# A change to a kernel

A Trainium2 kernel in raw Bass. Each change is traced through the code before it is run; then its result is given, and at the end why.

## The inputs

From the reference program:

~~~python
kernel_name = 'mk_decoder_postln_d1_seqx_r8_5c6ec9'
~~~

The reference program's inputs, by name, type and shape:

~~~text
x: float32 [16, 64, 256]
ctx_1024: float32 [16, 64, 128]
L0_attn_Wq: float32 [256, 256]
L0_attn_Wk: float32 [256, 256]
L0_attn_Wv: float32 [256, 256]
L0_attn_Wo: float32 [256, 256]
L0_attn_Wbeta: float32 [256, 16]
L0_attn_ln_w: float32 [16, 16]
L0_attn_ln_b: float32 [16, 16]
L0_attn_Wg1: float32 [256, 16]
L0_attn_Wg2: float32 [16, 256]
L0_attn_norm_w: float32 [256]
L0_xattn_Wq: float32 [256, 2048]
L0_xattn_Wk: float32 [128, 2048]
L0_xattn_Wv: float32 [128, 2048]
L0_xattn_Wo: float32 [2048, 256]
L0_xattn_gq: float32 [128]
L0_xattn_gk: float32 [128]
L0_ffn_w_gate_up: float32 [1408, 256]
L0_ffn_w_down: float32 [256, 704]
~~~

## The kernel

This version passes the check below. Parts that the changes do not touch are left out, as marked.

~~~python
from contextlib import ExitStack
import concourse.bass as bass
from concourse import mybir
F32 = mybir.dt.float32
BF16 = mybir.dt.bfloat16
ALU = mybir.AluOpType
ACT = mybir.ActivationFunctionType
AX = mybir.AxisListType
P = 128
B, T, D = 16, 64, 256
H, DH, C = 16, 16, 16
NCH = T // C
KT = D // P
XH, XD, CD = 16, 128, 128
FF = 704
NT = B * T // P
CW = KT * B * C
G = KT * B
# ... lines 19 to 22 left out
ROUND = 12582912.0
TTT_EPS, RMS_EPS, LN_EPS, Q_EPS = 1e-6, 1e-5, 1e-5, 1e-8
# ... lines 25 to 31 stand in the diff
    with stack:
        slab_words = 53200
        stack.enter_context(nc.sbuf_tensor("slab", [P, slab_words], F32))
        base = nc.sbuf_base - slab_words * 4
        cursor = [0]
        at_of = {}
        def place(name, words, dtype=F32, parts=P, over=None):
            n = words if dtype == F32 else words * 2
            if over:
                at_of[name] = at_of[over]
                return nc.alloc_sbuf_tensor_at(name, [parts, n], dtype, offset=base + at_of[over] * 4)
            at_of[name] = cursor[0]
            t = nc.alloc_sbuf_tensor_at(name, [parts, n], dtype, offset=base + cursor[0] * 4)
            cursor[0] += (words + 7) // 8 * 8
            assert cursor[0] <= slab_words, (name, cursor[0])
            return t
# ... lines 48 to 51 left out
        tri = place("tri", C)
        eps_t = place("eps_t", 8)
        mhalf = place("mhalf", 16)
# ... lines 55 to 61 stand in the diff
        s2 = place("s2", D)
        wo = place("wo", KT * D)
        ogt = place("ogt", KT * B * T)
        kt_at = cursor[0]
        kt = place("kt", XH * B * T)
        after_kt = cursor[0]
        cursor[0] = kt_at
# ... lines 69 to 73 left out
        assert cursor[0] <= kt_at + 6 * XH * P
        cursor[0] = kt_at + 6 * XH * P
# ... lines 76 to 81 stand in the diff
        ak = place("ak", G * (C + 32), over="ctx2")
        ttt_at = cursor[0]
        kq = place("kq", NCH * G * 2 * C)
# ... lines 85 to 91 stand in the diff
        qbR = place("qbR", NCH * CW)
        sgR = place("sgR", NCH * CW)
        negeta = place("negeta", NCH * G)
# ... lines 95 to 109 left out
        prelim_end = cursor[0]
        cursor[0] = chain_at
# ... lines 112 to 119 left out
        m12 = place("m12", 2 * G)
        m1, m2 = m12[:, 0:G], m12[:, G:2 * G]
# ... lines 122 to 127 stand in the diff
        winv = place("winv", 16)
        ksq = place("ksq", 2 * BANK)
        cursor[0] = at_of["wR"]
        rr = place("rr", D)
        assert cursor[0] <= chain_at
        cursor[0] = chain_at
        qt = place("qt", XH * P)
        pr = place("pr", 2 * XH * T)
# ... lines 136 to 140 left out
        xq = place("xq", D // 2, BF16)
        xqt = place("xqt", KT * P // 2, BF16)
        hqt = place("hqt", NK2 * P // 2, BF16)
        rkb = place("rkb", 2 * XH * T)
        pt, x2, st6, mv, rstd, am, inv, sx, sh, qf, yd, x3 = late.values()
        cursor[0] = at_of["kq"] + NT * D
        x1t = place("x1t", 2 * KT * P)
# ... lines 148 to 154 stand in the diff
        for n, at in enumerate((at_of["pR"], at_of["qbR"], at_of["sgR"], at_of["pR"] + KT * BANK)):
            cursor[0] = at
            xwq.append(place("xwq%d" % n, KT * BANK))
        cursor[0] = at_of["qbR"] + KT * BANK
        us = place("us", FF)
        assert cursor[0] <= at_of["sgR"]
# ... lines 161 to 166 stand in the diff
        def bank(n, w=BANK, at=0):
# ... lines 168 to 173 stand in the diff
                sems[name] = stack.enter_context(nc.semaphore(name))
            return sems[name]
        def groups(ap, w):
            return ap.rearrange("p (g w) -> p g w", w=w)
        def spread(ap, n, w):
            return ap.rearrange("p (g o) -> p g o", o=1).broadcast_to([P, n, w])
# ... lines 180 to 193 left out
        for kind, by in (("k", "dve"), ("q", "act"), ("v", "dve")):
# ... lines 195 to 197 left out
        for half in range(2):
# ... lines 199 to 216 left out
        def emptied_by(n):
            by = jobs[n][2]
            return sem("prep_" + by), sum(1 for j in jobs[:n + 1] if j[2] == by)
# ... lines 220 to 233 stand in the diff
            by = turns[at][3]
            return sem("turn_" + by), sum(1 for t in turns[:at + 1] if t[3] == by)
# ... lines 236 to 247 stand in the diff
            def load(dst, src, name):
                sp.dma_start(dst, src).then_inc(sem("ld_" + name), 16)
# ... lines 250 to 258 left out
            for t, v in ((wR, ln_w.rearrange("h e -> (h e)")), (bR, ln_b.rearrange("h e -> (h e)"))):
                for j in range(4):
# ... lines 261 to 268 stand in the diff
            load(gks[:, 0:1], gk.rearrange("(p o) -> p o", o=1), "gain")
# ... lines 270 to 273 left out
            def roots_to_rows(half):
                sp.wait_ge(sem("k_rooted"), half + 1)
                krow = (krow0, krow1)[half]
                for odd in range(2):
                    at = 64 * half + 32 * odd
                    sp.dma_start(kroot[half].rearrange("b (r o) t -> o r b t", o=2)[odd],
                                 krow[at:at + XH // 2, :].rearrange("p (b t) -> p b t", t=T)).then_inc(sem("k_rows_out"), 16)
                sp.wait_ge(sem("k_rows_out"), 32 * (half + 1))
                sp.dma_start(kinv[:, half * T:(half + 1) * T], kroot[half].rearrange("b h t -> (b h) t")).then_inc(sem("k_roots_in"), 16)
            def scales_out(half):
                sp.wait_ge(sem("k_inverted"), half + 1)
                sp.dma_start(kscale[half * B // 2:(half + 1) * B // 2, :].rearrange("b (h t) -> (b h) t", t=T),
                             kinv[:, half * T:(half + 1) * T]).then_inc(sem("k_scales_out"), 16)
            def scale_rows(i):
                sp.wait_ge(sem("k_scales_out"), 16 * (i // 4 + 1))
                if i >= 2:
                    sp.wait_ge(sem("s_read"), i - 1)
                for b2 in range(2):
                    sp.dma_start(rkb[b2 * T:(b2 + 1) * T, (i % 2) * XH * T:(i % 2 + 1) * XH * T],
                                 kscale[2 * i + b2:2 * i + b2 + 1, :].broadcast_to([T, XH * T])).then_inc(sem("ld_rkb%d" % (i % 2)), 16)
# ... lines 294 to 316 stand in the diff
                    t = i - 3
                    sp.wait_ge(sem("x3_ready"), t + 1)
# ... lines 319 to 324 stand in the diff
        def _(pe):
            mm = nc.tensor.matmul
            def wait(pair):
                pe.wait_ge(*pair)
            def open_job(kind, *key):
                n = index_of[(kind, key)]
                if n >= 8:
                    wait(emptied_by(n - 8))
# ... lines 333 to 365 left out
            for hh in range(KT):
# ... lines 367 to 373 stand in the diff
                    b = n * 8 + t
                    last = nc.tensor.transpose(bank(bk, T, t * T), ctx2[0:T, b * CD:(b + 1) * CD], ident[0:T, 0:T])
# ... lines 376 to 390 left out
            for n in range(4):
# ... lines 392 to 394 left out
                lo, hi = (0, 6) if part == 0 else (6, NW1)
# ... lines 396 to 421 left out
            def key_sum(n):
                half, h = n // XH, n % XH
                rows = slice(64 * half + 32 * (h % 2), 64 * half + 32 * (h % 2) + 32)
                pe.wait_ge(sem("k_squared"), n + 1)
# ... lines 426 to 443 stand in the diff
                        yield g, j, slice(32 * j, 32 * j + 32)
# ... lines 445 to 471 left out
            wait(emptied_by(max(n for n in range(len(jobs)) if n % 8 == 4)))
            scores_ttt(0, 0)
# ... lines 474 to 501 stand in the diff
                    wait(turn_emptied(*turns[at - 2][:3]))
                return 6 + at % 2
            def turn_done(ins):
                ins.then_inc(sem("turn_done"), 1)
            def q_quarter(i, qn):
                n = 4 * i + qn
                if qn == 0:
                    pe.wait_ge(sem("tp_evac"), tp_of[("x1t", i, 0)] + 1)
# ... lines 510 to 520 left out
                    pe.wait_ge(sem("tp_evac"), n - 1)
                return 2 + n % 2
            def q_transpose(i, n):
                pe.wait_ge(sem("q_evac"), 4 * i + n + 1)
                bk = open_tp("qt", i, n)
                for t in range(4):
                    last = nc.tensor.transpose(bank(bk, P, t * P), qtok[:, (n % 2) * BANK + t * P:(n % 2) * BANK + (t + 1) * P], ident[:, :])
                last.then_inc(sem("tp_done"), 1)
            def p_transpose(i):
                pe.wait_ge(sem("p_ready"), i + 1)
                for n in range(2):
                    bk = open_tp("pt", i, n)
                    for t in range(4):
                        col = (i % 2) * XH * T + (n * 4 + t) * P
                        last = nc.tensor.transpose(bank(bk, P, t * P), pr[:, col:col + P], ident[:, :])
                    last.then_inc(sem("tp_done"), 1)
            def scores(i):
                pe.wait_ge(sem("tp_evac"), tp_of[("qt", i, 3)] + 1)
                if i >= 1:
                    pe.wait_ge(sem("s_read"), i)
                for h in range(XH):
                    for b2 in range(2):
                        last = mm(ps[b2 * T:(b2 + 1) * T, 4 * BANK + h * T:4 * BANK + (h + 1) * T],
# ... lines 544 to 569 stand in the diff
                o = bank(bk).bitcast(BF16)
                for k in range(KT):
                    last = nc.tensor.transpose(o[:, k * P:(k + 1) * P], xq[:, k * P:(k + 1) * P], ident_b[:, :])
                last.then_inc(sem("tp_done"), 1)
            def gate_up(i, pieces):
                pe.wait_ge(sem("tp_evac"), tp_of[("xqt", i, 0)] + 1)
# ... lines 576 to 583 left out
                pe.wait_ge(sem("hq_ready"), i + 1)
# ... lines 585 to 589 left out
                last.then_inc(sem("tp_done"), 1)
            def ffn_down(i):
                pe.wait_ge(sem("tp_evac"), tp_of[("hqt", i, 0)] + 1)
# ... lines 593 to 597 left out
            def ttt_out(i):
                bk = open_turn("wo", i)
                for k in range(KT):
                    last = mm(bank(bk, D), ogt[:, k * B * T + i * P:k * B * T + (i + 1) * P], wo[:, k * D:(k + 1) * D],
                              start=k == 0, stop=k == KT - 1)
                turn_done(last)
            def x1_transpose(i):
                pe.wait_ge(sem("x1_ready"), i + 1)
                bk = open_tp("x1t", i, 0)
                for k in range(KT):
                    last = nc.tensor.transpose(bank(bk, P, k * P), xn[:, i * D + k * P:i * D + (k + 1) * P], ident[:, :])
                last.then_inc(sem("tp_done"), 1)
# ... lines 610 to 615 stand in the diff
                    q_quarter(i, 0)
                if last3:
# ... lines 618 to 660 stand in the diff
            act.wait_ge(sem("wg2_zero"), 1)
# ... lines 662 to 709 left out
            for n in range(4):
                bk = job_at("w1t", n)
                k, part = n // 2, n % 2
                lo, hi = (0, 6) if part == 0 else (6, NW1)
# ... lines 714 to 737 left out
            for k in range(KT):
                A(wo[:, k * D:(k + 1) * D], wo[:, k * D:(k + 1) * D], ACT.Copy, scale=nwc[:, k:k + 1]).then_inc(sem("wo_scaled"), 1)
            A(gks[:, 1:2], gks[:, 0:1], ACT.Copy, scale=gqs[:, 0:1]).then_inc(sem("gains"), 1)
            act.wait_ge(sem("gains"), 1)
            act.wait_ge(sem("consts"), 2)
            def key_roots(half):
                act.wait_ge(sem("k_summed"), (half + 1) * XH)
# ... lines 745 to 763 stand in the diff
            def state_root(c, h):
                own = slice(h * B, (h + 1) * B)
                root_of(vs[:, own], sdc[:, own], "vs_ready", 2 * (c - 1) + h + 1, "sd_ready")
            def output_square(c):
                act.wait_ge(sem("qh_read"), 2 * c + 2)
                A(osq[:, :], qhR[:, :], ACT.Square).then_inc(sem("o_squared"), 1)
            def gated_square(c):
                act.wait_ge(sem("og_ready"), c + 1)
# ... lines 772 to 805 stand in the diff
                return 6 + at % 2
            def freed(ins):
                ins.then_inc(sem("turn_act"), 1)
            def q_quarter(i, qn):
# ... lines 810 to 813 left out
                if n >= 2:
                    j, m = (i, qn - 2) if qn >= 2 else (i - 1, qn + 2)
                    act.wait_ge(sem("tp_done"), tp_of[("qt", j, m)] + 1)
                if qn == 0 and i >= 1:
                    act.wait_ge(sem("rq_ready"), i)
# ... lines 819 to 822 left out
            def tp_out(kind, i, n=0):
                at = tp_of[(kind, i, n)]
                src = bank(2 + at % 2)
                act.wait_ge(sem("tp_done"), at + 1)
# ... lines 827 to 838 left out
                else:
                    if i >= 2:
# ... lines 841 to 858 stand in the diff
                        .then_inc(sem("sg_ready"), 1)
            for i, cur, prev, last2, last3, nxt, nxt2 in pipeline():
                if cur:
# ... lines 862 to 897 stand in the diff
            steps = [0]
            def step(ins):
                steps[0] += 1
                ins.then_inc(sem("dve_step"), 1)
                dve.wait_ge(sem("dve_step"), steps[0])
# ... lines 903 to 1067 left out
            for c in range(NCH):
# ... lines 1069 to 1077 left out
                    output_sums(2 * c - 1)
                    output_inverse(2 * c - 1)
# ... lines 1080 to 1086 stand in the diff
                    output_sums(2 * c)
                after_own_terms(c, 1)
# ... lines 1089 to 1104 left out
            def turn(kind, i, n=0):
                at = turn_of[(kind, i, n)]
                dve.wait_ge(sem("turn_done"), at + 1)
                return 6 + at % 2
            def freed(ins, kind, i, n=0):
                ins.then_inc(sem("turn_dve"), 1)
                dve.wait_ge(*turn_emptied(kind, i, n))
            norms = [0]
            def norm_stats(src):
                step(V.bn_stats(st6[:, 0:6], src))
                V.bn_aggr(mv[:, 0:2], st6[:, 0:6]).then_inc(sem("var_ready"), 1)
                norms[0] += 1
            def norm_apply(dst, src):
                dve.wait_ge(sem("rstd_ready"), norms[0])
                return V.tensor_scalar(dst, src, mv[:, 0:1], rstd[:, 0:1], ALU.subtract, ALU.mult)
            def quantise(dst, src, scale_to):
                step(V.tensor_reduce(am[:, 0:1], src, AX.X, ALU.max, apply_absolute_value=True))
                step(V.tensor_scalar(scale_to, am[:, 0:1], 1.0 / 127.0, Q_EPS, ALU.mult, ALU.max))
                step(V.reciprocal(inv[:, 0:1], scale_to))
                step(V.tensor_scalar(dst[0], src, inv[:, 0:1], ROUND, ALU.mult, ALU.add))
# ... lines 1125 to 1134 stand in the diff
                dve.wait_ge(sem("x3_ready"), t + 1)
            dve.wait_ge(sem("ld_x"), 64)
            for i, cur, prev, last2, last3, nxt, nxt2 in pipeline():
# ... lines 1138 to 1171 stand in the diff
                    dve.wait_ge(sem("s_read"), i + 1)
                    step(V.tensor_reduce(mx[:, :], groups(z, T), AX.X, ALU.max))
                    V.tensor_tensor(groups(z, T), groups(z, T), spread(mx[:, :], XH, T), ALU.subtract).then_inc(sem("s_shifted"), 1)
                    if i == 0:
# ... lines 1176 to 1202 stand in the diff
            steps = [0]
            def step(ins):
                steps[0] += 1
                ins.then_inc(sem("pool_step"), 1)
                pool.wait_ge(sem("pool_step"), steps[0])
            GP.memset(wg2[:, :], 0.0).then_inc(sem("wg2_zero"), 1)
# ... lines 1209 to 1272 left out
            GP.tensor_tensor(qbR[:, own], qbR[:, own], sgR[:, own], ALU.mult).then_inc(sem("out_terms"), 1)
            pool.wait_ge(sem("out_terms"), 1)
            GP.tensor_tensor(chunk4(sgR[:, own]), chunk4(sgR[:, own]), per_feature(wR[:, :]), ALU.mult).then_inc(sem("out_terms"), 1)
# ... lines 1276 to 1279 left out
            def inverse_root():
                norms[0] += 1
                pool.wait_ge(sem("var_ready"), norms[0])
                step(GP.tensor_scalar(rstd[:, 1:2], mv[:, 1:2], LN_EPS, None, ALU.add))
# ... lines 1284 to 1306 stand in the diff
_OUTS = [((B, T, D), 'float32')]
def kernel(**inputs):
# ... lines 1309 to 1314 left out
    for name in _INS:
        a = _np.ascontiguousarray(inputs[name])
        arrays[f"in_{name}_dram"] = a
        args.append(nc.dram_tensor(f"in_{name}_dram", a.shape, _mybir.dt.from_np(a.dtype), kind="ExternalInput").ap())
    for i, (shape, dtype) in enumerate(_OUTS):
        dt = _mybir.dt.from_np(_np.dtype(dtype))
        args.append(nc.dram_tensor(f"out_{i}_dram", shape, dt, kind="ExternalOutput").ap())
# ... lines 1322 to 1325 left out
~~~

## The check

Each version is built for the chip and then run in the instruction-level simulator with its race detector on. The run must end, and the outputs must be finite and agree with the reference within bounds. A version can fail by a data race, a semaphore race, a deadlock, NaN or inf, wrong values, a read of memory that it has not written, or a refusal by the build. The simulator fills memory that was never written with NaN and refuses most reads of bytes that still belong to an earlier tile.

## Change 1, to the kernel above

~~~diff
--- before.py
+++ after.py
@@ -25,7 +25,15 @@
 BANK = 512
 GW = 2 * C + 32
 NKU = 2 * XH
-KEY_PLACES = [(2, 1, 2, 2, 1), (1, 2, 1, 1, 2, 1), (1, 2, 1, 1, 2, 1), (1, 2, 3, 2)]
+NVU = 4 * B
+NLATE = 20
+NVS = NVU - NLATE
+FILLS = ([u for n in range(XH) for u in (("key", n), ("row", n))]
+         + [u for n in range(12) for u in (("key", XH + n), ("row", XH + 2 * n), ("row", XH + 2 * n + 1))]
+         + [("row", n) for n in range(XH + 24, NVS)] + [("key", n) for n in range(NKU - 4, NKU)])
+FILL_PLACES = [(0, 2, 1, 2, 2, 1, 1), (1, 3, 2, 2, 5, 2, 1), (1, 3, 2, 2, 5, 2, 1), (1, 5, 0, 4, 5, 2, 18)]
+LATE_PLACES = {-2: 4, -1: 4, 0: 12}
+assert len(FILLS) == sum(map(sum, FILL_PLACES)) and sum(LATE_PLACES.values()) == NLATE
 def decoder_block(nc, x, ctx_in, Wq, Wk, Wv, Wo, Wbeta, ln_w, ln_b, Wg1, Wg2, norm_w,
                   XWq, XWk, XWv, XWo, gq, gk, w1_in, w2_in, out):
     stack = ExitStack()
@@ -55,7 +63,9 @@
         gqs = place("gqs", 8)
         gks = place("gks", 8)
         ctx2 = place("ctx2", B * CD)
+        rvb0 = place("rvb0", XH // 2 * D, over="ctx2")
         mvo = place("mvo", XH * D)
+        rva = place("rva", XH * D, over="mvo")
         w1t = place("w1t", KT * FF, BF16)
         w2t = place("w2t", NK2 * D // 2, BF16)
         s1 = place("s1", 2 * FF)
@@ -76,6 +86,13 @@
         xt = place("xt", KT * B * T)
         xwvt = place("xwvt", XH * CD)
         assert cursor[0] <= after_kt
+        vst = []
+        for n in range(3):
+            cursor[0] = kt_at + ((4 + n) * XH + 12) * P
+            vst.append(place("vst%d" % n, BANK))
+        cursor[0] = at_of["ctx2"] + G * (C + 32)
+        vst.append(place("vst3", BANK))
+        assert cursor[0] <= at_of["mvo"]
         cursor[0] = after_kt - BANK
         krow0 = place("krow0", BANK)
         assert cursor[0] == after_kt
@@ -85,7 +102,6 @@
         xn = place("xn", NT * D, over="kq")
         xwk = place("xwk", XH * XD)
         ctxt = place("ctxt", B * T)
-        krow1 = place("krow1", BANK, over="ctxt")
         pR = place("pR", NCH * CW)
         onehot = place("onehot", 64)
         kinv = place("kinv", P)
@@ -122,6 +138,8 @@
         vs, sdc, rs, rn = (place(n, G) for n in ("vs", "sdc", "rs", "rn"))
         qhR, osq, oR = (place(n, CW) for n in ("qhR", "osq", "oR"))
         ovs, osd, ors = (place(n, G) for n in ("ovs", "osd", "ors"))
+        krow1 = place("krow1", BANK)
+        assert cursor[0] <= prelim_end
         cursor[0] = max(cursor[0], prelim_end)
         kb = place("kb", 2 * CW)
         wsc = place("wsc", 16)
@@ -148,7 +166,7 @@
         qtok = place("qtok", 2 * BANK)
         qjunk = place("qjunk", BANK)
         assert cursor[0] <= at_of["xwk"]
-        cxp = place("cxp", XH * P)
+        rvb1 = place("rvb1", XH // 2 * D)
         gs = place("gs", FF)
         assert cursor[0] <= at_of["pR"]
         xwq = []
@@ -161,6 +179,8 @@
         cursor[0] = at_of["sgR"] + KT * BANK
         sg = place("sg", FF)
         hq = place("hq", FF // 2, BF16)
+        late_st = [us[:, 0:BANK], sg[:, 0:BANK], pr[:, XH * T:XH * T + BANK], pr[:, XH * T + BANK:2 * XH * T]]
+        rows_of = [(rvb0[:, :], rvb1[:, :]), (rva[:, 0:XH // 2 * D], rva[:, XH // 2 * D:XH * D])]
         qraw_ss, rq, mx, sm, rsm = (place(n, XH) for n in ("qss", "rq", "mx", "sm", "rsm"))
         assert cursor[0] <= at_of["wR"]
         ps = stack.enter_context(nc.psum_tensor("ps", [P, 8 * BANK], F32))
@@ -168,6 +188,7 @@
             return ps[:, n * BANK + at:n * BANK + at + w]
         kroot = nc.dram_tensor("kroot", [2, B // 2, XH, T], F32).ap()
         kscale = nc.dram_tensor("kscale", [B, XH * T], F32).ap()
+        vrow = nc.dram_tensor("vrow", [B, P, XH // 2 * D], F32).ap()
         sems = {}
         def sem(name):
             if name not in sems:
@@ -220,14 +241,16 @@
         def pipeline():
             for i in range(-2, NT + 3):
                 yield i, 0 <= i < NT, 0 <= i - 1 < NT, 0 <= i - 2 < NT, 0 <= i - 3 < NT, 0 <= i + 1 < NT, 0 <= i + 2 < NT
+        def late_rows(i):
+            before = sum(n for j, n in LATE_PLACES.items() if j < i)
+            return range(before, before + LATE_PLACES.get(i, 0))
         turns = []
         for i, cur, prev, last2, last3, nxt, nxt2 in pipeline():
             turns += [("down", i - 3, 0, "dve")] * last3
-            turns += [("cp", i - 1, n, "act") for n in range(2)] * prev
+            turns += [("gu", i - 2, n, "dve") for n in range(4)] * last2
             turns += [("wo", i + 2, 0, "dve")] * nxt2
-            turns += [("cp", i - 1, n, "act") for n in range(2, 4)] * prev
-            turns += [("gu", i - 2, n, "dve") for n in range(4)] * last2
             turns += [("y", i - 1, 0, "dve")] * prev
+            turns += [("row", n, 0, "act") for n in late_rows(i)]
         turn_of = {t[:3]: n for n, t in enumerate(turns)}
         def turn_emptied(kind, i, n=0):
             at = turn_of[(kind, i, n)]
@@ -236,12 +259,19 @@
         tps = []
         for i, cur, prev, last2, last3, nxt, nxt2 in pipeline():
             tps += [("hqt", i - 3, 0)] * last3
+            tps += [("xqt", i - 2, 0)] * last2
+            tps += [("qt", i, 0), ("qt", i, 1), ("qt", i, 2)] * cur
             tps += [("pt", i - 1, 0), ("pt", i - 1, 1)] * prev
-            tps += [("qt", i, 0), ("qt", i, 1), ("qt", i, 2)] * cur
-            tps += [("xqt", i - 2, 0)] * last2
             tps += [("qt", i, 3)] * cur
             tps += [("x1t", i + 1, 0)] * nxt
         tp_of = {t: n for n, t in enumerate(tps)}
+        def fill_emptied(f):
+            kind, n = FILLS[f]
+            return sem("key_emptied" if kind == "key" else "row_staged"), n + 1
+        def rows_stored(n):
+            return sem("rows_stored%d" % (n % 4)), 16 * (n // 4 + 1)
+        def late_stored(n):
+            return sem("late_stored%d" % (n % 4)), 16 * (n // 4 + 1)
         block = stack.enter_context(nc.Block())
         @block.sync
         def _(sp):
@@ -261,8 +291,7 @@
                     src = v.rearrange("(o a j w) -> o j a w", o=1, j=4, w=32)[:, j]
                     load(t[32 * j:32 * j + 32, :].rearrange("p (a w) -> p a w", w=32), src.broadcast_to([32, KT, 32]), "vec")
             load(w2n[:, :].rearrange("p (k n) -> p k n", n=FF), w2_in.rearrange("(k p) n -> p k n", p=P), "w2")
-            for half in range(2):
-                load(ctx2[half * T:(half + 1) * T, :].rearrange("p (b c) -> p b c", c=CD), ctx_in.rearrange("b s c -> s b c"), "ctx")
+            load(ctx2[0:T, :].rearrange("p (b c) -> p b c", c=CD), ctx_in.rearrange("b s c -> s b c"), "ctx")
             load(xwv[:, :], XWv, "xwv")
             load(xwo[:, :].rearrange("p (h n) -> p h n", n=D), XWo.rearrange("(h p) n -> p h n", p=XD), "xwo")
             load(xwk[:, :], XWk, "xwk")
@@ -294,23 +323,56 @@
             def load_xwq(qn):
                 load(xwq[qn][:, :].rearrange("p (k n) -> p k n", k=KT),
                      XWq[:, qn * BANK:(qn + 1) * BANK].rearrange("(k p) n -> p k n", p=P), "xwq%d" % qn)
-            roots_to_rows(0)
+            def store_rows(lo, hi):
+                for n in range(lo, hi):
+                    sp.wait_ge(sem("row_staged"), n + 1)
+                    b, m = n // 4, n % 4
+                    sp.dma_start(vrow[b, :, m * BANK:(m + 1) * BANK], vst[n % 4][:, :]).then_inc(sem("rows_stored%d" % (n % 4)), 16)
+            def store_late(n):
+                sp.wait_ge(*turn_emptied("row", n))
+                b, m = (NVS + n) // 4, (NVS + n) % 4
+                sp.dma_start(vrow[b, :, m * BANK:(m + 1) * BANK], late_st[n % 4]).then_inc(sem("late_stored%d" % (n % 4)), 16)
+            def load_rows(t, b2):
+                b = 2 * t + b2
+                for n in range(4 * b, 4 * b + 4):
+                    if n < NVS:
+                        sp.wait_ge(*rows_stored(n))
+                    else:
+                        sp.wait_ge(*late_stored(n - NVS))
+                if t >= 2:
+                    sp.wait_ge(sem("turn_done"), turn_of[("y", t - 2, 0)] + 1)
+                sp.dma_start(rows_of[t % 2][b2], vrow[b]).then_inc(sem("ld_rows%d" % (t % 2)), 16)
+            store_rows(0, 13)
             sp.wait_ge(sem("mg_done"), 2 * 2)
             load_xwq(0)
             load_x()
-            scales_out(0)
+            store_rows(13, 17)
+            roots_to_rows(0)
+            store_rows(17, 24)
             sp.wait_ge(sem("og_ready"), 2)
             load_xwq(1)
             load_xwq(2)
-            roots_to_rows(1)
+            store_rows(24, 36)
+            scales_out(0)
+            store_rows(36, NVS)
             sp.wait_ge(sem("mg_done"), 2 * NCH)
             load_xwq(3)
+            sp.wait_ge(*rows_stored(NVS - 1))
+            load_rows(0, 0)
+            sp.wait_ge(sem("key_done"), NKU)
+            load_rows(0, 1)
             sp.wait_ge(sem("k_summed"), NKU)
             scale_rows(0)
-            for half in range(2):
-                load(ctx2[half * T:(half + 1) * T, :].rearrange("p (b c) -> p b c", c=CD), ctx_in.rearrange("b s c -> s b c"), "ctx")
             scale_rows(1)
+            roots_to_rows(1)
+            for n in range(0, 8):
+                store_late(n)
             scales_out(1)
+            for n in range(8, NLATE):
+                store_late(n)
+            sp.wait_ge(sem("turn_done"), turn_of[("row", NLATE - 1, 0)] + 1)
+            for b2 in range(2):
+                load_rows(1, b2)
             o = out.rearrange("b t d -> (b t) d")
             for i in range(NT + 3):
                 if i >= 3:
@@ -319,6 +381,9 @@
                     sp.dma_start(o[t * P:(t + 1) * P, :], x3[:, (t % 2) * D:(t % 2 + 1) * D]).then_inc(sem("stored%d" % (t % 2)), 16)
                 if i + 2 < NT:
                     scale_rows(i + 2)
+                if 2 <= i + 1 < NT:
+                    for b2 in range(2):
+                        load_rows(i + 1, b2)
             sp.wait_ge(sem("stored0"), 16 * (NT // 2))
             sp.wait_ge(sem("stored1"), 16 * (NT // 2))
         @block.tensor
@@ -367,7 +432,7 @@
                 for half in range(2):
                     bk = open_job("gate", hh, half)
                     done(mm(bank(bk), wg2[:, hh * P:(hh + 1) * P], bgt[:, half * BANK:(half + 1) * BANK], start=True, stop=True))
-            pe.wait_ge(sem("ld_ctx"), 32)
+            pe.wait_ge(sem("ld_ctx"), 16)
             for n in range(2):
                 bk = open_job("ctxt", n)
                 for t in range(8):
@@ -426,18 +491,28 @@
                 at = 31 - h // 2
                 mm(bank(5)[rows, :], onehot[:, at:at + 32], ksq[:, (n % 2) * BANK:(n % 2 + 1) * BANK],
                    start=h < 2, stop=h >= XH - 2).then_inc(sem("k_summed"), 1)
-            def key_unit(n):
-                if n == 0:
-                    pe.wait_ge(sem("ld_xwk"), 16)
-                if n < NKU:
+            def row_unit(bk, n):
+                b, m = n // 4, n % 4
+                for odd in range(2):
+                    last = mm(ps[odd * T:(odd + 1) * T, bk * BANK:(bk + 1) * BANK], ctxt[:, b * T:(b + 1) * T],
+                              mvo[:, :].rearrange("p (h n) -> p h n", n=D)[:, 4 * m + odd:4 * m + odd + 3:2], start=True, stop=True)
+                return last
+            def fill_unit(f):
+                kind, n = FILLS[f]
+                bk = 6 + f % 2
+                if f >= 2:
+                    wait(fill_emptied(f - 2))
+                if kind == "row":
+                    row_unit(bk, n).then_inc(sem("row_done"), 1)
+                else:
+                    if n == 0:
+                        pe.wait_ge(sem("ld_xwk"), 16)
                     half, h = n // XH, n % XH
-                    if n >= 2:
-                        pe.wait_ge(sem("key_emptied"), n - 1)
-                    mm(bank(6 + n % 2), xwk[:, h * XD:(h + 1) * XD], ctxt[:, half * BANK:(half + 1) * BANK], start=True, stop=True)\
+                    mm(bank(bk), xwk[:, h * XD:(h + 1) * XD], ctxt[:, half * BANK:(half + 1) * BANK], start=True, stop=True)\
                         .then_inc(sem("key_done"), 1)
-                if n >= 2 and n % 2 == 0:
-                    key_sum(n - 2)
-                    key_sum(n - 1)
+                    if n >= 2 and n % 2 == 0:
+                        key_sum(n - 2)
+                        key_sum(n - 1)
             def tiles(h):
                 for g in range(h * B, (h + 1) * B):
                     for j in range(4):
@@ -474,28 +549,28 @@
             scores_ttt(0, 1)
             for by in ("act", "dve"):
                 pe.wait_ge(sem("prep_" + by), sum(1 for j in jobs if j[2] == by))
-            units = iter(range(NKU + 1))
-            def keys(n):
+            units = iter(range(len(FILLS)))
+            def fills(n):
                 for _ in range(n):
-                    key_unit(next(units))
+                    fill_unit(next(units))
             for c in range(NCH):
-                places = iter(KEY_PLACES[c])
+                places = FILL_PLACES[c]
                 if c >= 1:
                     state_products(c, 0)
-                    keys(next(places))
+                    fills(places[0])
                     state_products(c, 1)
-                keys(next(places))
+                fills(places[1])
                 if c < NCH - 1:
                     scores_ttt(c + 1, 0)
-                    keys(next(places))
+                    fills(places[2])
                     scores_ttt(c + 1, 1)
-                keys(next(places))
+                fills(places[3])
                 own_terms(c, 0)
-                keys(next(places))
+                fills(places[4] + places[5])
                 own_terms(c, 1)
-                for n in places:
-                    keys(n)
-            key_unit(next(units))
+                fills(places[6])
+            key_sum(NKU - 2)
+            key_sum(NKU - 1)
             def open_turn(kind, i, n=0):
                 at = turn_of[(kind, i, n)]
                 if at >= 2:
@@ -544,26 +619,18 @@
                                   qt[:, h * P + b2 * T:h * P + (b2 + 1) * T],
                                   kt[:, (i * XH + h) * P + b2 * T:(i * XH + h) * P + (b2 + 1) * T], start=True, stop=True)
                 last.then_inc(sem("sc_done"), 1)
-            def context_sum(i, n):
-                b2, odd = n // 2, n % 2
-                if n == 0:
-                    pe.wait_ge(sem("tp_evac"), tp_of[("pt", i, 1)] + 1)
-                    if i == 0:
-                        pe.wait_ge(sem("ld_ctx"), 64)
-                bk = open_turn("cp", i, n)
-                rows = slice(odd * T, odd * T + T)
-                b = 2 * i + b2
-                turn_done(mm(bank(bk), ctx2[rows, b * CD:(b + 1) * CD],
-                             pt[rows, :].rearrange("p (h q) -> p h q", q=P)[:, :, b2 * T:(b2 + 1) * T], start=True, stop=True))
-            def attention_out(i, heads):
-                for h in heads:
-                    if h == 0:
-                        wait(turn_emptied("cp", i, 3))
-                        open_turn("y", i)
-                    last = mm(bank(6 + turn_of[("y", i, 0)] % 2, D), cxp[:, h * P:(h + 1) * P], mvo[:, h * D:(h + 1) * D],
-                              start=h == 0, stop=h == XH - 1)
-                if h == XH - 1:
-                    turn_done(last)
+            def late_row(n):
+                bk = open_turn("row", n)
+                turn_done(row_unit(bk, NVS + n))
+            def attend(i):
+                pe.wait_ge(sem("tp_evac"), tp_of[("pt", i, 1)] + 1)
+                pe.wait_ge(sem("ld_rows%d" % (i % 2)), 32 * (i // 2 + 1))
+                bk = open_turn("y", i)
+                for hp in range(XH // 2):
+                    for b2 in range(2):
+                        last = mm(ps[b2 * T:(b2 + 1) * T, bk * BANK:bk * BANK + D], pt[:, hp * P + b2 * T:hp * P + (b2 + 1) * T],
+                                  rows_of[i % 2][b2][:, hp * D:(hp + 1) * D], start=hp == 0, stop=hp == XH // 2 - 1)
+                turn_done(last)
             def x_transpose_q(i):
                 pe.wait_ge(sem("xq_ready"), i + 1)
                 bk = open_tp("xqt", i, 0)
@@ -610,6 +677,7 @@
             pe.wait_ge(sem("o_feat"), NCH)
             pe.wait_ge(sem("wo_scaled"), KT)
             pe.wait_ge(sem("key_emptied"), NKU)
+            pe.wait_ge(sem("row_staged"), NVS)
             pe.wait_ge(sem("k_rooted"), 2)
             for i, cur, prev, last2, last3, nxt, nxt2 in pipeline():
                 if cur:
@@ -618,43 +686,33 @@
                     h_transpose(i - 3)
                 if cur:
                     q_quarter(i, 1)
-                if prev:
-                    p_transpose(i - 1)
                 if last3:
                     ffn_down(i - 3)
-                if cur:
-                    q_quarter(i, 2)
-                    q_transpose(i, 0)
-                if prev:
-                    context_sum(i - 1, 0)
-                    context_sum(i - 1, 1)
-                if cur:
-                    q_quarter(i, 3)
-                    q_transpose(i, 1)
-                if nxt2:
-                    ttt_out(i + 2)
-                if prev:
-                    context_sum(i - 1, 2)
-                if cur:
-                    q_transpose(i, 2)
                 if last2:
                     x_transpose_q(i - 2)
-                if prev:
-                    context_sum(i - 1, 3)
-                if last2:
                     gate_up(i - 2, range(0, 2))
                 if cur:
-                    q_transpose(i, 3)
+                    q_transpose(i, 0)
+                    q_quarter(i, 2)
                 if last2:
                     gate_up(i - 2, range(2, 4))
                 if cur:
+                    q_transpose(i, 1)
+                    q_quarter(i, 3)
+                if nxt2:
+                    ttt_out(i + 2)
+                if cur:
+                    q_transpose(i, 2)
+                if prev:
+                    p_transpose(i - 1)
+                    attend(i - 1)
+                if cur:
+                    q_transpose(i, 3)
                     scores(i)
-                if prev:
-                    attention_out(i - 1, range(0, 8))
                 if nxt:
                     x1_transpose(i + 1)
-                if prev:
-                    attention_out(i - 1, range(8, XH))
+                for n in late_rows(i):
+                    late_row(n)
         @block.scalar
         def _(act):
             A = nc.scalar.activation
@@ -745,19 +803,28 @@
                 rows = slice(64 * half, 64 * half + 64)
                 A((krow0, krow1)[half][rows, :], bank(5)[rows, :], ACT.Sqrt, bias=eps_t[rows, 1:2], scale=1.0 / XD)\
                     .then_inc(sem("k_rooted"), 1)
-            def key_unit(n):
-                if n < NKU:
-                    half, h = n // XH, n % XH
-                    act.wait_ge(sem("key_done"), n + 1)
-                    if n >= 2:
-                        act.wait_ge(sem("k_summed"), n - 1)
-                    A(ksq[:, (n % 2) * BANK:(n % 2 + 1) * BANK], bank(6 + n % 2), ACT.Square).then_inc(sem("k_squared"), 1)
-                    if n == XH + 12:
-                        act.wait_ge(sem("k_rows_out"), 32)
-                    o = kt[:, :].rearrange("p (i h t) -> p h i t", h=XH, t=P)[:, h, half * 4:half * 4 + 4]
-                    A(o, bank(6 + n % 2).rearrange("p (i t) -> p i t", t=P), ACT.Copy, scale=gks[:, 1:2]).then_inc(sem("key_emptied"), 1)
-                if n >= XH and n % XH == 0:
-                    key_roots(n // XH - 1)
+            def fill_unit(f):
+                kind, n = FILLS[f]
+                bk = 6 + f % 2
+                if kind == "row":
+                    act.wait_ge(sem("row_done"), n + 1)
+                    if n >= 4:
+                        act.wait_ge(*rows_stored(n - 4))
+                    A(vst[n % 4][:, :], bank(bk), ACT.Copy).then_inc(sem("row_staged"), 1)
+                    return
+                half, h = n // XH, n % XH
+                act.wait_ge(sem("key_done"), n + 1)
+                if n >= 2:
+                    act.wait_ge(sem("k_summed"), n - 1)
+                A(ksq[:, (n % 2) * BANK:(n % 2 + 1) * BANK], bank(bk), ACT.Square).then_inc(sem("k_squared"), 1)
+                if n == XH + 12:
+                    act.wait_ge(sem("k_rows_out"), 32)
+                    for r in range(NVS - 4, NVS):
+                        act.wait_ge(*rows_stored(r))
+                o = kt[:, :].rearrange("p (i h t) -> p h i t", h=XH, t=P)[:, h, half * 4:half * 4 + 4]
+                A(o, bank(bk).rearrange("p (i t) -> p i t", t=P), ACT.Copy, scale=gks[:, 1:2]).then_inc(sem("key_emptied"), 1)
+                if n == XH:
+                    key_roots(0)
             def root_of(src, dst, ready, n, done):
                 act.wait_ge(sem(ready), n)
                 A(dst, src, ACT.Sqrt, bias=eps_t[:, 0:1], scale=1.0 / DH).then_inc(sem(done), 1)
@@ -772,34 +839,36 @@
                 A(osq[:, :], oR[:, :], ACT.Square).then_inc(sem("o_squared"), 1)
             def output_root(n):
                 root_of(ovs[:, :], osd[:, :], "ovs_ready", n, "osd_ready")
-            units = iter(range(NKU + 1))
-            def keys(n):
+            units = iter(range(len(FILLS)))
+            def fills(n):
                 for _ in range(n):
-                    key_unit(next(units))
+                    fill_unit(next(units))
             for c in range(NCH):
-                places = KEY_PLACES[c]
+                places = FILL_PLACES[c]
                 if c == 0:
                     k_blocks(1)
-                    for n in places:
-                        keys(n)
+                    fills(sum(places))
                     continue
                 output_square(c - 1)
-                keys(places[0])
+                fills(places[0])
                 state_root(c, 0)
                 if c < NCH - 1:
                     k_blocks(c + 1)
-                keys(places[1])
+                fills(sum(places[1:4]))
                 output_root(2 * c - 1)
                 state_root(c, 1)
-                for n in places[2:-2]:
-                    keys(n)
+                fills(places[4])
                 gated_square(c - 1)
-                keys(places[-2])
+                fills(places[5])
                 output_root(2 * c)
-                keys(places[-1])
-            key_unit(next(units))
+                if c < NCH - 1:
+                    fills(places[6])
+            fills(3)
             output_root(2 * NCH - 1)
+            fills(5)
             output_root(2 * NCH)
+            fills(FILL_PLACES[NCH - 1][6] - 8)
+            key_roots(1)
             def turn(kind, i, n=0):
                 at = turn_of[(kind, i, n)]
                 act.wait_ge(sem("turn_done"), at + 1)
@@ -841,18 +910,18 @@
                         act.wait_ge(sem("q_done"), 4 * (i - 2) + 4)
                     ins = A(x1t[:, (i % 2) * D:(i % 2 + 1) * D], src[:, 0:D], ACT.Copy)
                 ins.then_inc(sem("tp_evac"), 1)
-            def context_out(i, n):
-                b2, odd = n // 2, n % 2
-                bk = turn("cp", i, n)
-                if n == 0 and i >= 1:
-                    act.wait_ge(sem("turn_done"), turn_of[("y", i - 1, 0)] + 1)
-                o = cxp[:, :].rearrange("p (h r q) -> p r h q", r=2, q=P)[:, odd, :, b2 * T:(b2 + 1) * T]
-                freed(A(o, bank(bk).rearrange("p (h q) -> p h q", q=T), ACT.Copy))
+            def late_row(n):
+                bk = turn("row", n)
+                if n >= 4:
+                    act.wait_ge(*late_stored(n - 4))
+                freed(A(late_st[n % 4], bank(bk), ACT.Copy))
             def exp_p(i):
                 act.wait_ge(sem("z_ready"), i + 1)
                 z = pr[:, (i % 2) * XH * T:(i % 2 + 1) * XH * T]
                 A(z, z, ACT.Exp, scale=XD ** -0.5).then_inc(sem("e_ready"), 1)
             def silus(i):
+                if i == 0:
+                    act.wait_ge(*late_stored(NLATE - 3))
                 for n in range(2):
                     act.wait_ge(*turn_emptied("gu", i, 2 * n))
                     A(sg[:, n * FP:(n + 1) * FP], gs[:, n * FP:(n + 1) * FP], ACT.Silu, scale=sx[:, 8 * (i % 3):8 * (i % 3) + 1])\
@@ -862,36 +931,32 @@
                     q_quarter(i, 0)
                 if last3:
                     tp_out("hqt", i - 3)
+                if i >= 2 and prev:
+                    exp_p(i - 1)
                 if cur:
                     q_quarter(i, 1)
+                if last2:
+                    tp_out("xqt", i - 2)
+                if cur:
+                    tp_out("qt", i, 0)
+                if last2:
+                    silus(i - 2)
+                if cur:
+                    q_quarter(i, 2)
+                    tp_out("qt", i, 1)
+                    q_quarter(i, 3)
+                    tp_out("qt", i, 2)
                 if prev:
                     tp_out("pt", i - 1, 0)
                     tp_out("pt", i - 1, 1)
                 if cur:
-                    tp_out("qt", i, 0)
-                    q_quarter(i, 2)
-                if prev:
-                    context_out(i - 1, 0)
-                    context_out(i - 1, 1)
-                if cur:
-                    tp_out("qt", i, 1)
-                    q_quarter(i, 3)
-                if prev:
-                    context_out(i - 1, 2)
-                if cur:
-                    tp_out("qt", i, 2)
-                if last2:
-                    tp_out("xqt", i - 2)
-                if prev:
-                    context_out(i - 1, 3)
-                if cur:
                     tp_out("qt", i, 3)
-                if last2:
-                    silus(i - 2)
                 if nxt:
                     tp_out("x1t", i + 1)
-                if cur:
-                    exp_p(i)
+                for n in late_rows(i):
+                    if n == NLATE - 6:
+                        exp_p(0)
+                    late_row(n)
         @block.vector
         def _(dve):
             V = nc.vector
@@ -1080,7 +1145,7 @@
                 chain(c, 1)
                 if c >= 1:
                     dve.wait_ge(sem("qh_used"), c)
-                if c == 2:
+                if c == 3:
                     key_scales(0)
                 after_own_terms(c, 0)
                 if c >= 1:
@@ -1125,10 +1190,15 @@
                 return V.tensor_scalar(dst[1], dst[0], ROUND, None, ALU.subtract)
             def sh_of(t):
                 return sh[:, 8 * (t % 2):8 * (t % 2) + 1]
-            def x3_out(t):
+            def late_space(n):
+                dve.wait_ge(*late_stored(NLATE - 4 + n))
+            def down_out(t):
+                bk = turn("down", t)
+                freed(V.tensor_tensor(yd[:, :], bank(bk, D), s2[:, :], ALU.mult), "down", t)
                 step(V.scalar_tensor_tensor(out=rr[:, :], in0=yd[:, :], scalar=sh_of(t), in1=x2[:, (t % 3) * D:(t % 3 + 1) * D],
                                             op0=ALU.mult, op1=ALU.add))
                 norm_stats(rr[:, :])
+            def x3_out(t):
                 if t >= 2:
                     dve.wait_ge(sem("stored%d" % (t % 2)), 16 * (t // 2))
                 norm_apply(x3[:, (t % 2) * D:(t % 2 + 1) * D], rr[:, :]).then_inc(sem("x3_ready"), 1)
@@ -1138,34 +1208,56 @@
                 if i == 0:
                     key_scales(1)
                 if last3:
-                    bk = turn("down", i - 3)
-                    freed(V.tensor_tensor(yd[:, :], bank(bk, D), s2[:, :], ALU.mult), "down", i - 3)
-                    if i != NT + 1:
-                        x3_out(i - 3)
-                if nxt2:
-                    bk = turn("wo", i + 2)
-                    freed(V.tensor_tensor(rr[:, :], bank(bk, D), xn[:, (i + 2) * D:(i + 3) * D], ALU.add), "wo", i + 2)
-                    norm_stats(rr[:, :])
+                    down_out(i - 3)
                 if last2:
                     t = i - 2
                     sc = sx[:, 8 * (t % 3):8 * (t % 3) + 1]
+                    if t == 0:
+                        late_space(0)
                     for n in range(2):
                         bk = turn("gu", t, 2 * n)
                         V.tensor_tensor(gs[:, n * FP:(n + 1) * FP], bank(bk, FP), s1[:, n * FP:(n + 1) * FP], ALU.mult).then_inc(sem("turn_dve"), 1)
                         bk = turn("gu", t, 2 * n + 1)
                         V.tensor_tensor(us[:, n * FP:(n + 1) * FP], bank(bk, FP), s1[:, FF + n * FP:FF + (n + 1) * FP], ALU.mult).then_inc(sem("turn_dve"), 1)
+                if last3:
+                    x3_out(i - 3)
+                if prev:
+                    z = pr[:, ((i - 1) % 2) * XH * T:((i - 1) % 2 + 1) * XH * T]
+                    dve.wait_ge(sem("e_ready"), i)
+                    step(V.tensor_reduce(sm[:, :], groups(z, T), AX.X, ALU.add))
+                    V.reciprocal(rsm[:, :], sm[:, :]).then_inc(sem("rsm_ready"), 1)
+                    if i == 1:
+                        dve.wait_ge(sem("rsm_ready"), 1)
+                        V.tensor_tensor(groups(z, T), groups(z, T), spread(rsm[:, :], XH, T), ALU.mult).then_inc(sem("p_ready"), 1)
                 if last2:
                     dve.wait_ge(*turn_emptied("gu", t, 3))
                     dve.wait_ge(sem("sg_ready"), 2 * t + 2)
                     step(V.scalar_tensor_tensor(out=us[:, :], in0=us[:, :], scalar=sc, in1=sg[:, :], op0=ALU.mult, op1=ALU.mult))
+                    quantise((gs[:, :], hq[:, :]), us[:, :], sh_of(t)).then_inc(sem("hq_ready"), 1)
                 if nxt2:
+                    bk = turn("wo", i + 2)
+                    freed(V.tensor_tensor(rr[:, :], bank(bk, D), xn[:, (i + 2) * D:(i + 3) * D], ALU.add), "wo", i + 2)
+                    norm_stats(rr[:, :])
                     norm_apply(xn[:, (i + 2) * D:(i + 3) * D], rr[:, :]).then_inc(sem("x1_ready"), 1)
                     dve.wait_ge(sem("x1_ready"), i + 3)
+                if prev:
+                    t = i - 1
+                    bk = turn("y", t)
+                    xo = x2[:, (t % 3) * D:(t % 3 + 1) * D]
+                    freed(V.tensor_tensor(rr[:, :], bank(bk, D), xn[:, t * D:(t + 1) * D], ALU.add), "y", t)
+                    norm_stats(rr[:, :])
+                    step(norm_apply(xo, rr[:, :]))
+                    if t >= 1:
+                        dve.wait_ge(sem("tp_done"), tp_of[("xqt", t - 1, 0)] + 1)
+                    quantise((qf[:, :], xq[:, :]), xo, sx[:, 8 * (t % 3):8 * (t % 3) + 1]).then_inc(sem("xq_ready"), 1)
                 if cur:
                     z = pr[:, (i % 2) * XH * T:(i % 2 + 1) * XH * T]
                     s = ps[:, 4 * BANK:6 * BANK]
                     dve.wait_ge(sem("sc_done"), i + 1)
                     dve.wait_ge(sem("ld_rkb%d" % (i % 2)), 32 * (i // 2 + 1))
+                    if i == 1:
+                        late_space(2)
+                        late_space(3)
                     if i >= 2:
                         dve.wait_ge(sem("tp_done"), tp_of[("pt", i - 2, 1)] + 1)
                     V.tensor_tensor(z, s, rkb[:, (i % 2) * XH * T:(i % 2 + 1) * XH * T], ALU.mult).then_inc(sem("s_read"), 1)
@@ -1176,27 +1268,6 @@
                         dve.wait_ge(sem("s_shifted"), 1)
                         dve.wait_ge(sem("rq_ready"), 1)
                         V.tensor_tensor(groups(z, T), groups(z, T), spread(rq[:, :], XH, T), ALU.mult).then_inc(sem("z_ready"), 1)
-                if last2:
-                    quantise((gs[:, :], hq[:, :]), us[:, :], sh_of(i - 2)).then_inc(sem("hq_ready"), 1)
-                    if i == NT + 1:
-                        x3_out(i - 3)
-                if cur:
-                    dve.wait_ge(sem("e_ready"), i + 1)
-                    step(V.tensor_reduce(sm[:, :], groups(z, T), AX.X, ALU.add))
-                    V.reciprocal(rsm[:, :], sm[:, :]).then_inc(sem("rsm_ready"), 1)
-                    if i == 0:
-                        dve.wait_ge(sem("rsm_ready"), 1)
-                        V.tensor_tensor(groups(z, T), groups(z, T), spread(rsm[:, :], XH, T), ALU.mult).then_inc(sem("p_ready"), 1)
-                if prev:
-                    t = i - 1
-                    bk = turn("y", t)
-                    xo = x2[:, (t % 3) * D:(t % 3 + 1) * D]
-                    freed(V.tensor_tensor(rr[:, :], bank(bk, D), xn[:, t * D:(t + 1) * D], ALU.add), "y", t)
-                    norm_stats(rr[:, :])
-                    step(norm_apply(xo, rr[:, :]))
-                    if t >= 1:
-                        dve.wait_ge(sem("tp_done"), tp_of[("xqt", t - 1, 0)] + 1)
-                    quantise((qf[:, :], xq[:, :]), xo, sx[:, 8 * (t % 3):8 * (t % 3) + 1]).then_inc(sem("xq_ready"), 1)
         @block.gpsimd
         def _(pool):
             GP = nc.gpsimd
@@ -1284,23 +1355,26 @@
                 GP.tensor_tensor(rstd[:, 0:1], rstd[:, 1:2], mhalf[:, 0:1], ALU.pow).then_inc(sem("rstd_ready"), 1)
             pool.wait_ge(sem("o_feat"), NCH)
             for i, cur, prev, last2, last3, nxt, nxt2 in pipeline():
+                if i >= 2 and prev:
+                    z = pr[:, ((i - 1) % 2) * XH * T:((i - 1) % 2 + 1) * XH * T]
+                    pool.wait_ge(sem("rq_ready"), i)
+                    pool.wait_ge(sem("s_shifted"), i)
+                    GP.tensor_tensor(groups(z, T), groups(z, T), spread(rq[:, :], XH, T), ALU.mult).then_inc(sem("z_ready"), 1)
                 if last3:
                     inverse_root()
+                if i >= 2 and prev:
+                    pool.wait_ge(sem("rsm_ready"), i)
+                    GP.tensor_tensor(groups(z, T), groups(z, T), spread(rsm[:, :], XH, T), ALU.mult).then_inc(sem("p_ready"), 1)
+                if nxt2:
+                    inverse_root()
+                if prev:
+                    inverse_root()
                 if cur:
-                    z = pr[:, (i % 2) * XH * T:(i % 2 + 1) * XH * T]
+                    if i >= 1:
+                        pool.wait_ge(sem("z_ready"), i)
                     pool.wait_ge(sem("q_evac"), 4 * i + 4)
                     step(GP.tensor_scalar(rq[:, :], qraw_ss[:, :], 1.0 / XD, RMS_EPS, ALU.mult, ALU.add))
                     GP.tensor_tensor(rq[:, :], rq[:, :], mhalf[:, :], ALU.pow).then_inc(sem("rq_ready"), 1)
-                if nxt2:
-                    inverse_root()
-                if cur and i > 0:
-                    pool.wait_ge(sem("rq_ready"), i + 1)
-                    pool.wait_ge(sem("s_shifted"), i + 1)
-                    GP.tensor_tensor(groups(z, T), groups(z, T), spread(rq[:, :], XH, T), ALU.mult).then_inc(sem("z_ready"), 1)
-                    pool.wait_ge(sem("rsm_ready"), i + 1)
-                    GP.tensor_tensor(groups(z, T), groups(z, T), spread(rsm[:, :], XH, T), ALU.mult).then_inc(sem("p_ready"), 1)
-                if prev:
-                    inverse_root()
 _INS = ['x', 'ctx_1024', 'L0_attn_Wq', 'L0_attn_Wk', 'L0_attn_Wv', 'L0_attn_Wo', 'L0_attn_Wbeta', 'L0_attn_ln_w', 'L0_attn_ln_b',
         'L0_attn_Wg1', 'L0_attn_Wg2', 'L0_attn_norm_w', 'L0_xattn_Wq', 'L0_xattn_Wk', 'L0_xattn_Wv', 'L0_xattn_Wo',
         'L0_xattn_gq', 'L0_xattn_gk', 'L0_ffn_w_gate_up', 'L0_ffn_w_down']
~~~

### Trace

1. Hunks in order.
- Constants: FILLS, FILL_PLACES and LATE_PLACES replace KEY_PLACES.
- Placement: rvb0 over ctx2, rva over mvo, vst0..2 inside kt, vst3 in the ctx2 tail; krow1 moves from ctxt to after ors; cxp becomes rvb1; late_st borrows us, sg and half of pr.
- DRAM: vrow.
- turns and tps: "cp" removed, "row" added, both reordered.
- SP: one ctx load, then row stores and loads.
- PE: fill_unit, late_row, attend.
- ACT: fill_unit, late_row, exp_p deferred.
- DVE and Pool: reordered stages.

2. Counts. NVU=64, NVS=44. FILLS has 32+36+4+4=76 entries; FILL_PLACES sums are 9, 16, 16 and 35, which is 76. LATE is 4+4+12=20. ACT's last chunk runs 1+9+5+2, then 3, 5 and 10, which is 35. Both engines consume 0..75 in the same order.

3. Fill banks. PE writes bank `6 + f % 2` after `wait(fill_emptied(f - 2))`. Key 28 is f=72 and waits for row 42. Key 30 (f=74) needs key_emptied 29; ACT's key 28 needs k_summed 27, and PE issued sums 26 and 27 with key 28. Key 31 needs key_emptied 30, so k_summed 28, which is met. The tail sums 30 and 31. Key 16 issues sums 14 and 15 before ACT's `key_roots(0)` needs 16. Half 1 accumulates in partitions 64-127, other quadrants than the ACT read.

4. Does row staging deadlock with SP? ACT stages row n after rows_stored(n-4).
- Row 17 (f=34, c=2) needs row 13, behind mg_done 4, a chunk 1 event.
- Row 21 (f=40) needs row 17, behind k_rooted 1, set at f=32.
- Row 28 (f=51) needs row 24, behind og_ready 2. ACT passed that in gated_square(1).
- Row 40 (f=68) needs row 36, behind k_inverted 1 from DVE at c=3. ACT has by then issued output_root(8) at f=65, so DVE owes nothing to later fills.
No cycle in the printed lines.

5. ACT now runs fills(sum(places[1:4])) before output_root(2c-1), so that root waits for PE to pass scores_ttt(c+1,1). Would scores_ttt wait for something DVE does after output_inverse? Its waits are in lines 445 to 471, left out. k_blocks(c+1) precedes on ACT. This stays open.

6. Staging memory. vst0 is kt words 9728..10240, vst1 11776..12288, vst2 13824..14336 (the tail of xt), krow0 15872..16384. The first write, row 0, follows row_done, and PE issued it after both prep_* totals, so PE's prep reads are over. Readers of lines 69 to 73 on other engines are not printed. Keys 28..31 write heads 12..15 of i=4..7 over all four; ACT waits k_rows_out 32 and rows_stored for 40..43. vst3 is ctx2 1536..2048, just past ak (32*48=1536), and ends exactly at mvo.

7. rvb0 (2048 words) covers ak and vst3. SP waits mg_done 8 and rows_stored(43); row 43 (f=71) was computed after own_terms(3,1) in PE order, and the Trainium skill's tensor engine page says matmuls complete in program order. rvb1 needs key_done 32, so the xwk region is finished. rva replaces mvo after turn_done of row 19, the last mvo reader. gs over ctxt is written only after a gu turn, which PE runs after every late row.

8. krow1 now sits in the chain region. ACT writes it in key_roots(1) and SP reads it after scale_rows(1). Could rkb, pr's late half, or st6 share those words? The offsets need lines 112 to 119 and 136 to 140, left out. A pt overlap would be ordered if DVE's key_scales(1) waits for k_roots_in. The late_st or rkb overlap cannot be settled; the printed bound is only `assert cursor[0] <= prelim_end`. This is the weakest point.

9. Arithmetic of rows. row_unit puts heads 4m+odd and 4m+odd+2 in partition half odd; two heads of 256 fill 512. The store column m*512+j*256 is pair hp=2m+j. The slice end reaches 16 at m=3, odd=1. pt holds (odd,s) in partitions and hp*128+token in columns; attend multiplies K=128 by rows hp*D, which sums both heads, with b2 choosing batch 2i+b2. The two b2 groups write different quadrants, so each start clears only its own bits. Values agree with the former context times mvo.

10. Turn and tp orders. PE runs down, gu 0..3, wo, y, row: the list's order. Tps hqt, xqt, qt0..2, pt, qt3, x1t match PE and ACT. y(0) at i=1 waits for row 19's emptying. q_quarter(i,2) on ACT waits qt0, which PE issues before it; quarter 3 waits qt1, likewise. ACT silus(i-2) needs gu turns, and PE's second pair follows q_transpose(0) and q_quarter(2), needing only quarter 0's evacuation.

11. pt reuse: the "cp" waits are gone. ACT overwrites pt for i-1 after tp_done of its transpose, which PE issued after attend(i-2). In-order completion closes this. hq is rewritten after gu turns that follow h_transpose(i-3) on PE.

12. Softmax chain. Iteration 0: DVE sets z_ready 1, ACT does exp_p(0) before late row 14, and DVE sums at i=1. Late row 12 needs late_stored(8), behind scales_out(1), behind key_scales(1) at the start of DVE's i=0; roots_to_rows(1) precedes all store_late, so no loop. At i=2 Pool scales z(1), ACT exp, DVE rsm, Pool p. Norm order on DVE is down, wo, y, the same as Pool's three inverse_root calls. rr and mv survive from down_out to x3_out, since only gu work lies between. rq is rewritten after z_ready i. At i=8, exp_p(7) still runs.

13. Borrowed space. us waits late_stored(16), sg late_stored(17), pr's second half 18 and 19: each the last user of its slot. One semaphore per slot, one DMA in flight each, since row n waits for n-4. ld_rows0 and 1 reach 32 per tile; the t+2 load waits for y(t).

14. SP tail: at i=1 it waits y(0) and loads t=2; at i=3 x3_ready 1, scale_rows(5), then t=4 for PE iteration 5. The t=3 load, issued at SP i=2, precedes attend(3) in iteration 4. Progress holds.

15. Forecast: no certain fault on the printed lines. What remains is krow1's unseen neighbours (a race) and scores_ttt's unseen waits (a deadlock). The riskiest new access that can be followed is the rvb0 load over ak and vst3, closed by `sp.wait_ge(*rows_stored(NVS - 1))`. A pass is expected.

Verdict before the run: it passes the check (chance of passing: 73 in 100).

### Result

The version passed the check. It also gave the right result on a Trainium2 chip.

## Why change 1 passed

A near version failed with a data race:

~~~text
RaceCondition: Single-core race (core 0)
READ(rq_168) without proper synchronization with prior op WRITE(rq_168) which is Pool instruction #69, but this READ is only synchronized with Pool instructions through #68.
Prior Instruction I-5701 :  PL TensorTensor wait:S[pool_step]>=25 out=[dt.float32@rq_168_set:[[16, 128], [1, 16]]] in=[dt.float32@rq_168_set:[[16, 128], [1, 16]], dt.float32@mhalf_55_set:[[16, 128], [1, 16]]] op=AluOpType.pow  update:S[rq_ready]++1
[cut]
~~~

From that version to this one:

~~~diff
--- before.py
+++ after.py
@@ -1358,4 +1358,5 @@
                 if i >= 2 and prev:
                     z = pr[:, ((i - 1) % 2) * XH * T:((i - 1) % 2 + 1) * XH * T]
+                    pool.wait_ge(sem("rq_ready"), i)
                     pool.wait_ge(sem("s_shifted"), i)
                     GP.tensor_tensor(groups(z, T), groups(z, T), spread(rq[:, :], XH, T), ALU.mult).then_inc(sem("z_ready"), 1)
~~~

The easily broken place is the Pool scaling of `z`. The change moves it from the tile's own iteration to the top of the next one. There it directly follows the Pool `pow` that writes `rq` and increments `rq_ready`, with no Pool instruction between them when `i` is at least 2.

The line that keeps it right is `pool.wait_ge(sem("rq_ready"), i)`. Tiles 0 to i-1 have given exactly i increments, so the wait covers the write for tile i-1. The near version lacks only this line. Its message names the write, I-5701, `op=AluOpType.pow ... update:S[rq_ready]++1`, as Pool instruction #69, while the reader is synchronized only through #68. The reader's text is cut; it is likely this multiply.

`s_shifted` cannot replace the wait: DVE waits for `rq_ready` only for tile 0. The earlier kernel had `pool.wait_ge(sem("rq_ready"), i + 1)` before the multiply. The reverse hazard, overwriting `rq` too early, is held by `pool.wait_ge(sem("z_ready"), i)`.

The rule comes from the message: program order on Pool does not count as synchronization. The GPSIMD page warns only of partitions that a different core wrote; here both operands cover all 128 partitions, so it does not show harm on a chip. The near version on a chip: not run.

The trace in hindsight. The forecast was right, but no step closed the risk that the near version exposes. Step 12 came closest: "rq is rewritten after z_ready i" covers only the overwrite, not the read after the `pow`, and the `rq_ready` wait is never quoted. Recounted: 76 fills, 44 early and 20 late rows, last chunk 35, row 40 at f=68, `vst2` at words 13824 to 14336.

Steps 5, 6 and 8 rested on left-out lines. The pass shows no deadlock through `scores_ttt` and no race reported on the staging buffers or `krow1` in the simulator; the printed code still does not show why.

To carry over. When a Pool instruction is moved so that it directly follows the Pool instruction that writes its operand, check for a wait that covers that writer (here on its own semaphore, `rq_ready`) or an explicit drain, with the wait's count redone for the shifted iteration, as well as the wait that guards the next overwrite.
